# A change to a kernel

A Trainium2 kernel in raw Bass for eight cores. Each change is traced through the code before it is run; then its result is given, and at the end why.

## The inputs

From the reference program:

~~~python
kernel_name = 'mk_recurrent_d1_jaxref_2048_fd1d37'
def setup_inputs(seed: int = 0):
    np.random.seed(seed)
    _w = jnp.asarray
    def _L0_attn_setup():
        import jax, jax.numpy as jnp
        import numpy as np
        N_EMBD = 2048
        N_Q_HEAD = 16
        N_KV_HEADS = 4
        HEAD_SIZE = N_EMBD // N_Q_HEAD
        GROUP = N_Q_HEAD // N_KV_HEADS
        ROPE_BASE = 10000.0
        def apply_rope(x, seq_offset=0):
            B, H, T, D = x.shape
            half = D // 2
            inv_freq = 1.0 / ROPE_BASE ** (jnp.arange(0, half, dtype=jnp.float32) / half)
            pos = jnp.arange(seq_offset, seq_offset + T, dtype=jnp.float32)
            ang = pos[:, None] * inv_freq[None, :]
            cos = jnp.cos(ang)[None, None].astype(x.dtype)
            sin = jnp.sin(ang)[None, None].astype(x.dtype)
            x1, x2 = (x[..., :half], x[..., half:])
            return jnp.concatenate([x1 * cos - x2 * sin, x2 * cos + x1 * sin], axis=-1)
        key = jax.random.key(seed)
        k0, k1, k2, k3, k4 = jax.random.split(key, 5)
        B, T = (4, 2048)
        s = 1.0 / np.sqrt(N_EMBD)
        x = jax.random.normal(k0, (B, T, N_EMBD), dtype=jnp.float32)
        Wq = jax.random.normal(k1, (N_Q_HEAD * HEAD_SIZE, N_EMBD), dtype=jnp.float32) * s
        Wk = jax.random.normal(k2, (N_KV_HEADS * HEAD_SIZE, N_EMBD), dtype=jnp.float32) * s
        Wv = jax.random.normal(k3, (N_KV_HEADS * HEAD_SIZE, N_EMBD), dtype=jnp.float32) * s
        Wp = jax.random.normal(k4, (N_EMBD, N_Q_HEAD * HEAD_SIZE), dtype=jnp.float32) * s
        return {'x': x, 'Wq': Wq, 'Wk': Wk, 'Wv': Wv, 'Wp': Wp}
    _L0_attn_in = _L0_attn_setup()
    def _L0_ffn_setup():
        import jax, jax.numpy as jnp
        import numpy as np
        ZERO_POINT = 128.0
        def _dequant(wq, scale):
            return (wq.astype(jnp.float32) - ZERO_POINT) * scale[:, None]
        key = jax.random.key(seed)
        ks = jax.random.split(key, 7)
        H, I = (2048, 8192)
        B, S = (2, 2048)
        hidden_state = jax.random.normal(ks[0], (B, S, H), dtype=jnp.float32)
        gate_w = jax.random.randint(ks[1], (I, H), 0, 256, dtype=jnp.int32)
        up_w = jax.random.randint(ks[2], (I, H), 0, 256, dtype=jnp.int32)
        down_w = jax.random.randint(ks[3], (H, I), 0, 256, dtype=jnp.int32)
        gate_scale = jax.random.uniform(ks[4], (I,), dtype=jnp.float32) * 0.02
        up_scale = jax.random.uniform(ks[5], (I,), dtype=jnp.float32) * 0.02
        down_scale = jax.random.uniform(ks[6], (H,), dtype=jnp.float32) * 0.02
        return {'hidden_state': hidden_state, 'gate_w': gate_w, 'gate_scale': gate_scale, 'up_w': up_w, 'up_scale': up_scale, 'down_w': down_w, 'down_scale': down_scale}
    _L0_ffn_in = _L0_ffn_setup()
    _d = {
        "L0_attn_x": _L0_attn_in["x"],
        "L0_attn_Wq": _L0_attn_in["Wq"],
        "L0_attn_Wk": _L0_attn_in["Wk"],
        "L0_attn_Wv": _L0_attn_in["Wv"],
        "L0_attn_Wp": _L0_attn_in["Wp"],
        "L0_ffn_gate_w": _L0_ffn_in["gate_w"],
        "L0_ffn_gate_scale": _L0_ffn_in["gate_scale"],
        "L0_ffn_up_w": _L0_ffn_in["up_w"],
        "L0_ffn_up_scale": _L0_ffn_in["up_scale"],
        "L0_ffn_down_w": _L0_ffn_in["down_w"],
        "L0_ffn_down_scale": _L0_ffn_in["down_scale"],
    }
    _x0 = _d["L0_attn_x"]
    _d["L0_attn_x"] = jax.random.normal(jax.random.fold_in(jax.random.key(seed), 1), (8, 2048, 2048), dtype=_x0.dtype)
    del _x0
    return _d
~~~

## The kernel

This version passes the check below. Parts that the changes do not touch are left out, as marked.

~~~python
import numpy as np
from contextlib import ExitStack
import concourse.bass as bass
import concourse.mybir as mybir
from concourse.bass_utils import run_bass_kernel_spmd
from concourse.alu_op_type import AluOpType as OP
F32 = mybir.dt.float32
BF16 = mybir.dt.bfloat16
I32 = mybir.dt.int32
AF = mybir.ActivationFunctionType
AX = mybir.AxisListType.X
T = 2048
CD = 2048
FI = 8192
NT = 16
NCC = 16
NIC = 64
NU = 256
NP = NU // 2
SC = float(1.0 / np.sqrt(128.0))
KB = 1024
SEM_NAMES = (
    ["cst", "msk", "tab", "a_st", "a_mv", "a_sd", "a_rc", "a_mb", "a_xn", "a_tp", "a_ev",
     "kv_mm", "rp", "v_ev", "q_mm", "wv_ld", "prep", "t_sum", "kt_ld", "v_ld",
# ... lines 25 to 31 stand in the diff
    + [f"wq_ld{r}" for r in range(2)] + [f"w_ld{r}" for r in range(2)]
    + [f"qp_ld{r}" for r in range(2)] + [f"y_st{r}" for r in range(2)]
# ... lines 34 to 41 stand in the diff
    return g, tt, h4, 128 * (tt + 1)
def chunks(u):
    s = unit(u)[3]
# ... lines 45 to 50 left out
NS = 128
F16 = mybir.dt.float16
YORD = [0, 1, 2, 3]
CJOBS = ([(cb, jc) for cb in range(4) for jc in YORD[0:2]]
         + [(cb, jc) for jc in YORD[2:4] for cb in range(4)]
         + [(cb, jc) for cq in range(1, 4) for jc in YORD for cb in range(4 * cq, 4 * cq + 4)])
CBANK = [5, 7, 6, 0, 1, 2, 3, 4]
def y_last(jc):
    return max(p for p in range(NP) if unit(2 * p)[1] // 4 == jc)
def step(n):
    return n // 4, n // 2, n % 2, n % 4 >= 2
def early(n):
    return [] if n in (32, 64, 96) else [2 * n]
def late(n):
# ... lines 65 to 70 stand in the diff
    S = {n: es.enter_context(nc.semaphore(n)) for n in SEM_NAMES}
    def din(name, shape, dt):
        return nc.dram_tensor(name, shape, dt, kind="ExternalInput").ap()
    x_d = din("x", [T, CD], F32)
    xT_d = din("xT", [CD, T], F32)
# ... lines 76 to 81 left out
    dw_d = din("dw", [32, 128, 4096], I32)
# ... lines 83 to 85 left out
    cos_d = din("cost", [128, T], F32)
    sin_d = din("sint", [128, T], F32)
    idn_d = din("idn", [128, 128], BF16)
# ... lines 89 to 100 stand in the diff
    idh = small("idh_s", 128, F16)
    msk = small("msk_s", 128, BF16)
    gs_c = small("gs_c", 64)
# ... lines 104 to 109 stand in the diff
    rc = [small(f"rc{r}", 1) for r in range(4)]
    mb = [small(f"mb{r}", 1) for r in range(4)]
    nm2 = [small(f"nm2_{r}", 2) for r in range(4)]
    nm = [small(f"nm{r}", 1) for r in range(4)]
    ls2 = [small(f"ls2_{r}", 2) for r in range(4)]
    ls = [small(f"ls{r}", 1) for r in range(4)]
    rl = [small(f"rl{r}", 1) for r in range(4)]
    def at(name, kb, cols, dt):
        with ExitStack() as tmp:
            if kb:
                tmp.enter_context(nc.sbuf_tensor(f"pad_{name}", [128, int(kb * KB)],
                                                 mybir.dt.uint8))
            return tmp.enter_context(nc.sbuf_tensor(name, [128, cols], dt))
    def bank(name, b, n, dt=F32):
        with ExitStack() as tmp:
            if b:
                tmp.enter_context(nc.psum_tensor(f"pad_{name}", [128, 512 * b], F32))
            return tmp.enter_context(
                nc.psum_tensor(name, [128, (512 if dt == F32 else 1024) * n], dt))
# ... lines 129 to 151 left out
    ga = [at(f"ga{r}", 144 + 2 * r, 512, F32) for r in range(8)]
    KT = at("KT", 176, T, BF16)
    V = at("V", 180, NT * 128, BF16)
    s1 = [at(f"s1_{r}", 184 + 2 * r, 512, F32) for r in range(2)]
    s5 = at("s5", 188, 512, F32)
    rr = at("rr", 190, 512, F32)
    qq = at("qq", 192, 512, F32)
    hs = [at(f"hs{r}", (194, 195, 196, 197, 200, 202, 203, 204)[r], 512, BF16) for r in range(8)]
    qp = [at(f"qp{r}", 198 + r, 512, BF16) for r in range(2)]
    ys = [at(f"ys{r}", 201 + 0.5 * r, 256, BF16) for r in range(2)]
    wp = [at(f"wp{r}", (160, 164, 168, 172, 144, 148, 152, 156)[r], 2048, BF16)
# ... lines 163 to 174 stand in the diff
    o_ps = bank("o_ps", 4, 1)
    X_ps = bank("X_ps", 5, 1)
# ... lines 177 to 184 stand in the diff
        return YC[jc][:, hd * 512:hd * 512 + 512]
    def sync_program(e):
        for tt in range(NT):
# ... lines 188 to 193 left out
        for q in range(64):
            h, jc = q // 4, q % 4
            e.wait_ge(S["rp"], 4 * (16 + q + 1))
            e.dma_start(q_scr[h // 4, :, 4 * jc:4 * jc + 4, h % 4, :],
                        qst[jc][:].rearrange("p (a t) -> p a t", a=4)
                        ).then_inc(S[f"q_st{jc}"], 16)
# ... lines 200 to 207 left out
        for n in range(NS):
# ... lines 209 to 214 left out
            if n in (32, 64, 96):
                load_kt(e, n // 32)
# ... lines 217 to 232 stand in the diff
        store_y(e, NS - 1)
# ... lines 234 to 269 stand in the diff
            e.wait_ge(S["s_mm"], CH0[4 * (b - 1)])
        if b == 0:
# ... lines 272 to 283 left out
    def transpose_p(e, u):
        g, tt, h4, s = unit(u)
# ... lines 286 to 291 left out
                :, 0:tt + 1, (u % 2) * 128:(u % 2) * 128 + 128],
            E[u % 2][:, 0:s]).then_inc(S[f"tr{u % 4}"], 16)
# ... lines 294 to 326 stand in the diff
            e.wait_ge(S[f"xld{t}"], 16)
            e.dma_start(wk[j][:], wk_d[j]).then_inc(S[f"wk_ld{j}"], 16)
# ... lines 329 to 339 left out
        for n in range(NS):
# ... lines 341 to 353 left out
            e.tensor_tensor(qq[:], qq[:], s5[:], OP.add).then_inc(S["c22"], 1)
# ... lines 355 to 357 left out
        e.wait_ge(S["hh"], 4 * 64)
        e.wait_ge(S["c_mm"], 8)
# ... lines 360 to 379 stand in the diff
        e.dma_start(wq[h % 2][:], wq_d[h]).then_inc(S[f"wq_ld{h % 2}"], 16)
    def load_wp(e, cb):
        e.dma_start(wp[cb % 8][:], wp_d[cb]).then_inc(S[f"wp_ld{cb % 8}"], 16)
    def load_w(e, mt):
        e.dma_start(raw[mt % 2][:], (uw_d if mt % 2 else gw_d)[mt // 2]
                    ).then_inc(S[f"w_ld{mt % 2}"], 16)
    def t_sum(e, i, dst, x, y):
        if i > 1:
            e.wait_ge(S["t_sum"], i - 1)
        e.tensor_tensor(dst, x, y, OP.subtract).then_inc(S["t_sum"], 1)
# ... lines 390 to 409 left out
    def ln_tail(e, tt):
# ... lines 411 to 415 left out
        e.scalar_tensor_tensor(mb[tt % 4][:], mv[tt % 4][:, 0:1], -1.0, rc[tt % 4][:],
                               OP.mult, OP.mult).then_inc(S["a_mb"], 1)
    def rope(e, i, ps, jc, dst, scale):
        a, b = t1[i % 2], t2[i % 2]
        c0, c1 = jc * 512, jc * 512 + 512
        e.wait_ge(S[f"cos_ld{jc}"], 32)
        if i >= 2:
            e.wait_ge(S["rp"], 4 * (i - 1))
        e.scalar_tensor_tensor(a[:], ps[:], scale, cos_b[:, c0:c1], OP.mult, OP.mult
                               ).then_inc(S["rp"], 1)
        e.scalar_tensor_tensor(b[0:64, :], ps[64:128, :], scale, sin_b[64:128, c0:c1],
                               OP.mult, OP.mult).then_inc(S["rp"], 1)
        e.scalar_tensor_tensor(b[64:128, :], ps[0:64, :], scale, sin_b[0:64, c0:c1],
                               OP.mult, OP.mult).then_inc(S["rp"], 1)
        e.wait_ge(S["rp"], 4 * i + 3)
        e.tensor_tensor(dst, a[:], b[:], OP.add).then_inc(S["rp"], 1)
    def w_sub(e, mt):
        e.wait_ge(S[f"w_ld{mt % 2}"], 16 * (mt // 2 + 1))
        e.tensor_scalar(raw[mt % 2][:], raw[mt % 2][:], -128.0, None, OP.add
                        ).then_inc(S["w_sub"], 1)
    def w_sums(e, mt, first):
        w, z = raw[mt % 2], ws[mt % 2]
        a11, a12, a21, a22 = (w[:, i * 1024:i * 1024 + 1024] for i in range(4))
        z1, z2, z3, z4 = (z[:, i * 1024:i * 1024 + 1024] for i in range(4))
        e.wait_ge(S["w_sub"], mt + 1)
        if first:
            if mt >= 2:
                e.wait_ge(S["p3"], 2 * (mt - 1))
            e.tensor_tensor(z1, a21, a22, OP.add).then_inc(S["w_sum"], 1)
            e.wait_ge(S["w_sum"], 4 * mt + 1)
            e.tensor_tensor(z2, z1, a11, OP.subtract).then_inc(S["w_sum"], 1)
        else:
            e.tensor_tensor(z3, a11, a21, OP.subtract).then_inc(S["w_sum"], 1)
            e.wait_ge(S["w_sum"], 4 * mt + 2)
            e.tensor_tensor(z4, a12, z2, OP.subtract).then_inc(S["w_sum"], 1)
    def row_max(e, u):
# ... lines 452 to 459 left out
        if len(ch) == 2:
            e.wait_ge(S["mx"], CH0[u + 1])
            e.tensor_tensor(nm[u % 4][:], nm2[u % 4][:, 0:1], nm2[u % 4][:, 1:2],
                            OP.min).then_inc(S["nmin"], 1)
    def normalise(e, u):
        ch, s = chunks(u), unit(u)[3]
        e.wait_ge(S["ex"], CH0[u + 1])
        if len(ch) == 2:
            e.tensor_tensor(ls[u % 4][:], ls2[u % 4][:, 0:1], ls2[u % 4][:, 1:2],
                            OP.add).then_inc(S["lsum"], 1)
# ... lines 470 to 474 left out
        e.tensor_scalar(E[u % 2][:, 0:s], E[u % 2][:, 0:s], rl[u % 4][:], None,
                        OP.mult).then_inc(S["nrm"], 1)
    def h_part(e, n, i, src):
        k2, mt, half, up = step(n)
# ... lines 479 to 491 stand in the diff
            ln_tail(e, tt)
        for c in range(4):
# ... lines 494 to 522 left out
        for n in range(NS):
            k2, mt, half, up = step(n)
# ... lines 525 to 529 left out
            e.tensor_tensor(rr[:], Y_ps[:], s1[n % 2][:], OP.add).then_inc(S["r"], 1)
# ... lines 531 to 538 left out
            e.tensor_tensor(qq[:], Y_ps[:], s1[n % 2][:], OP.add).then_inc(S["q"], 1)
# ... lines 540 to 548 left out
            e.tensor_tensor(rr[:], Z_ps[:], rr[:], OP.add).then_inc(S["c12"], 1)
# ... lines 550 to 553 left out
            e.tensor_tensor(s1[n % 2][:], Y_ps[:], s1[n % 2][:], OP.add
                            ).then_inc(S["c21"], 1)
            if up:
                e.wait_ge(S["c12"], n + 1)
                h_part(e, n, 2, rr)
            if more:
                if half:
# ... lines 561 to 603 stand in the diff
            e.wait_ge(S["a_rc"], tt - 3)
        e.activation(sd[tt % 4][:], mv[tt % 4][:, 1:2], AF.Sqrt, bias=eps_c[:], scale=1.0
                     ).then_inc(S["a_sd"], 1)
    def ln_apply(e, tt):
# ... lines 608 to 610 left out
        e.activation(xnb[tt % 2][:], xr[tt % 4][:], AF.Identity, bias=mb[tt % 4][:],
                     scale=rc[tt % 4][:]).then_inc(S["a_xn"], 1)
    def xnT_evict(e, tt):
        e.wait_ge(S["a_tp"], tt + 1)
        e.activation(XC[tt // 4][:].rearrange("p (c t) -> p c t", c=NCC)[
                         :, :, (tt % 4) * 128:(tt % 4 + 1) * 128],
                     tp[tt % 2][:].rearrange("p (c t) -> p c t", c=NCC),
                     AF.Identity).then_inc(S["a_ev"], 1)
    def v_evict(e, tt):
# ... lines 620 to 623 left out
        e.activation(vst[i][:], jb[i][:], AF.Identity).then_inc(S["v_ev"], 1)
    def kv_store(e, c, i):
        e.wait_ge(S["rp"], 4 * (4 * c + i + 1))
# ... lines 627 to 637 left out
    def y_evict(e, p):
# ... lines 639 to 641 left out
        e.activation(ys[p % 2][:], o_ps[:, 0:256], AF.Identity).then_inc(S["y_ev"], 1)
    def exps(e, u):
# ... lines 644 to 652 left out
        for i, (a, b) in enumerate(ch):
            e.activation(E[u % 2][:, a:b], sc[(CH0[u] + i) % 2][:, 0:b - a], AF.Exp,
                         bias=nm[u % 4][:], accum_out=ls2[u % 4][:, i:i + 1]
                         ).then_inc(S["ex"], 1)
    def gate_part(e, n, i, src):
        k2, mt, half, up = step(n)
        if k2 >= 1:
            e.wait_ge(S["hh"], 4 * (2 * (k2 - 1) + half) + i + 1)
        k = 2 * k2 + h_place(i)[0]
        e.activation(ga[4 * half + i][:], src[:], AF.Silu, scale=gs_c[:, k:k + 1]
                     ).then_inc(S["ga"], 1)
    def scalar_program(e):
        e.dma_start(idh[:], idh_d).then_inc(S["cst"], 16)
        cos_load(e, 0)
        e.dma_start(gs_c[:], gs_d).then_inc(S["tab"], 16)
        e.dma_start(us_c[:], us_d).then_inc(S["tab"], 16)
# ... lines 669 to 675 stand in the diff
            if tt >= 1:
                xnT_evict(e, tt - 1)
# ... lines 678 to 680 left out
        for c in range(4):
            t0 = 4 * c + 4
            if t0 < NT:
                ln_sqrt(e, t0 + 1)
                xnT_evict(e, t0)
# ... lines 686 to 708 left out
        for n in range(NS):
            k2, mt, half, up = step(n)
# ... lines 711 to 713 left out
            e.activation(s1[n % 2][:], X_ps[:], AF.Identity).then_inc(S["s1"], 1)
# ... lines 715 to 720 left out
            e.activation(s5[:], Z_ps[:], AF.Identity).then_inc(S["s5"], 1)
# ... lines 722 to 738 left out
            if not up:
                e.wait_ge(S["c21"], n + 1)
                gate_part(e, n, 3, s1[n % 2])
        exps(e, 2 * NS - 1)
        y_evict(e, NP - 1)
        for j, (cb, jc) in enumerate(CJOBS):
# ... lines 745 to 768 stand in the diff
            e.wait_ge(S["a_ev"], tt - 1)
        for cc in range(NCC):
# ... lines 771 to 773 left out
    def rows_job(e, dst, w, jc, done):
        for cc in range(NCC):
            i = e.matmul(dst[:], w[:, cc * 128:(cc + 1) * 128], xcol(cc, jc * 512, 512),
                         start=(cc == 0), stop=(cc == NCC - 1))
        i.then_inc(done, 1)
# ... lines 779 to 786 left out
    def v_job(e, c, i):
        tt = 4 * c + i
        if tt == 0:
            e.wait_ge(S["wv_ld"], 64)
        e.wait_ge(S["rp"], 4 * tt + 3)
# ... lines 792 to 795 left out
    def product(e, ps, w, blk, x, first, done):
# ... lines 797 to 800 left out
        i.then_inc(done, 1)
    def scores(e, u):
        g, tt, h4, s = unit(u)
# ... lines 804 to 808 left out
        for i, (a, b) in enumerate(chunks(u)):
# ... lines 810 to 812 left out
            for c0 in range(a, b, 512):
                c1 = min(c0 + 512, b)
# ... lines 815 to 820 left out
    def pv(e, p):
        g, tt, h4, s = unit(2 * p)
# ... lines 823 to 834 left out
    def proj_job(e, j):
        cb, jc = CJOBS[j]
        e.wait_ge(S[f"wp_ld{cb % 8}"], 16 * (cb // 8 + 1))
        if cb == 0:
            e.wait_ge(S[f"yc_ld{jc}"], 16)
        if j >= 8:
            e.wait_ge(S["c_ev"], j - 7)
        elif j == 0:
            piece_read(e, NS - 1, 0)
        elif j == 1:
            e.wait_ge(S["c12"], NS)
        elif j == 2:
            e.wait_ge(S["c21"], NS)
        elif j <= 6:
            e.wait_ge(S["ex"], CH0[NU])
        else:
            e.wait_ge(S["y_ev"], NP)
        for hd in range(NCC):
# ... lines 853 to 866 stand in the diff
            x_transposes(e, tt)
        for c in range(4):
# ... lines 869 to 876 left out
        for q in range(64):
            h, jc = q // 4, q % 4
# ... lines 879 to 882 left out
            else:
                e.wait_ge(S["rp"], 4 * (16 + q - 4) + 3)
            rows_job(e, jb[q % 4], wq[h % 2], jc, S["q_mm"])
        e.wait_ge(S["rp"], 4 * 80)
        e.wait_ge(S["msk"], 32)
        for n in range(NS):
            k2, mt, half, up = step(n)
# ... lines 890 to 892 left out
            e.wait_ge(S["w_sub"], mt + 1)
# ... lines 894 to 896 left out
            e.wait_ge(S["w_sum"], 4 * mt + 2)
# ... lines 898 to 903 left out
            e.wait_ge(S["w_sum"], 4 * mt + 3)
# ... lines 905 to 908 left out
            e.wait_ge(S["w_sum"], 4 * mt + 4)
            e.wait_ge(S["s5"], n + 1)
            product(e, Z_ps, z, 3, x["B22"], False, S["p3"])
            e.wait_ge(S["q"], n + 1)
            product(e, Y_ps, w, 3, x["T4"], False, S["p4"])
# ... lines 914 to 916 left out
                scores(e, u)
        for j in range(64):
# ... lines 919 to 945 stand in the diff
            sync_program(e)
        @block.gpsimd
# ... lines 948 to 960 left out
def _consts():
# ... lines 962 to 968 left out
    idh = (ii == jj).astype(np.float16)
    msk = np.where(jj > ii, -1e30, 0.0).astype(ml_dtypes.bfloat16)
    return (np.ascontiguousarray(cos.astype(np.float32)),
            np.ascontiguousarray(sin.astype(np.float32)),
            np.ascontiguousarray(idn), np.ascontiguousarray(idh), np.ascontiguousarray(msk))
def _slabs(w, rows, dt):
    w = np.asarray(w, dt)
    o, i = w.shape
    w = w.reshape(o // rows, rows, i // 128, 128).transpose(0, 3, 2, 1)
    return np.ascontiguousarray(w).reshape(o // rows, 128, (i // 128) * rows)
# ... lines 979 to 987 stand in the diff
           L0_ffn_down_w, L0_ffn_down_scale):
    x = np.ascontiguousarray(np.asarray(L0_attn_x, dtype=np.float32))
    cosf, sinf, idn, idh, msk = _consts()
    common = {
        "wq": _slabs(L0_attn_Wq, 128, np.float32),
        "wk": _slabs(L0_attn_Wk, 128, np.float32),
        "wv": _slabs(L0_attn_Wv, 512, np.float32).reshape(128, 8192),
# ... lines 995 to 1001 stand in the diff
            np.asarray(L0_ffn_up_scale, np.float32).reshape(64, 128).T),
        "ds": np.ascontiguousarray(
            np.asarray(L0_ffn_down_scale, np.float32).reshape(16, 128).T),
        "cost": cosf, "sint": sinf, "idn": idn, "idh": idh, "msk": msk,
    }
    in_maps = [dict(common, x=np.ascontiguousarray(x[b]),
                    xT=np.ascontiguousarray(x[b].T)) for b in range(8)]
# ... lines 1009 to 1017 left out
~~~

## The check

Each version is built for the chip and then run in the instruction-level simulator with its race detector on. The run must end, and the outputs must be finite and agree with the reference within bounds. A version can fail by a data race, a semaphore race, a deadlock, NaN or inf, wrong values, a read of memory that it has not written, or a refusal by the build. The simulator fills memory that was never written with NaN and refuses most reads of bytes that still belong to an earlier tile.

## Change 1, to the kernel above

~~~diff
--- before.py
+++ after.py
@@ -25,7 +25,9 @@
      "p1", "p2", "p3", "p4", "p5", "p6", "p7", "w_sub", "w_sum",
      "s1", "s5", "r", "q", "c22", "c12", "c21", "ga", "hh",
      "s_mm", "pv_mm", "mx", "nmin", "ex", "lsum", "rcl", "nrm", "y_ev",
-     "c_mm", "c_ev", "d_mm", "d_grp", "d_sub", "e_g", "e_sg", "e_o"]
+     "h_t", "c_mm", "c_ev", "d_mm", "d_sub", "d_sum",
+     "d_y1", "d_xa", "d_x1", "d_z1", "d_y2", "d_x2", "d_z2", "d_y3",
+     "e_g", "e_sg", "e_o0", "e_o1"]
     + [f"xld{r}" for r in range(4)] + [f"wk_ld{r}" for r in range(4)]
     + [f"cos_ld{r}" for r in range(4)] + [f"q_st{r}" for r in range(4)]
     + [f"k_st{r}" for r in range(4)] + [f"v_st{r}" for r in range(4)]
@@ -34,8 +36,8 @@
     + [f"yc_ld{r}" for r in range(4)]
     + [f"tr{r}" for r in range(4)] + [f"h_st{r}" for r in range(8)]
     + [f"wp_ld{r}" for r in range(8)] + [f"s_st{r}" for r in range(4)]
-    + [f"hT_ld{r}" for r in range(8)] + [f"wd_ld{r}" for r in range(4)]
-    + [f"xs_ld{r}" for r in range(4)] + [f"o_st{r}" for r in range(4)]
+    + [f"tb_ld{r}" for r in range(11)] + [f"wd_ld{r}" for r in range(3)]
+    + [f"xs_ld{r}" for r in range(2)] + [f"o_st{r}" for r in range(4)]
 )
 def unit(u):
     g, tt, h4 = u // 64, (u % 64) // 4, u % 4
@@ -65,6 +67,19 @@
     return [2 * n, 2 * n + 1] if n in (32, 64, 96) else [2 * n + 1]
 def h_place(i):
     return ((0, 0), (1, 1), (0, 1), (1, 0))[i]
+ND = 64
+HBLK = {"T2": 0, "B11": 1, "T1": 2, "T3": 3, "B21": 4, "B22": 5, "T4": 6}
+HSLOT = {"B11": 0, "B22": 1, "B21": 3, "T1": 0, "T3": 2, "T2": 1, "T4": 3}
+NTB = 11
+def dstep(d):
+    return d // 32, (d // 8) % 4, d % 8
+PARTS = {d: [] for d in range(ND + 1)}
+for _i, _qs in enumerate([[0], [1], [2], [3], [4], [5], [6], [7, 8], [9, 10], [11, 12],
+                          [13, 14], [15]]):
+    PARTS[25 + _i] += [(0, _q) for _q in _qs]
+for _i, _qs in enumerate([[0, 1], [2], [3, 4], [5], [6, 7], [8], [9, 10],
+                          [11, 12, 13, 14, 15]]):
+    PARTS[57 + _i] += [(1, _q) for _q in _qs]
 def build_program():
     nc = bass.Bass("TRN2", target_bir_lowering=False)
     es = ExitStack()
@@ -89,12 +104,12 @@
     idh_d = din("idh", [128, 128], F16)
     msk_d = din("msk", [128, 128], BF16)
     out_d = nc.dram_tensor("out", [CD, T], F32, kind="ExternalOutput").ap()
-    h_scr = nc.dram_tensor("h_scr", [FI, T], BF16, kind="Internal").ap()
+    h_scr = nc.dram_tensor("h_scr", [2, 4, 7, 128, 4096], BF16, kind="Internal").ap()
     s_scr = nc.dram_tensor("s_scr", [CD, T], BF16, kind="Internal").ap()
     k_scr = nc.dram_tensor("k_scr", [4, 128, T], BF16, kind="Internal").ap()
     v_scr = nc.dram_tensor("v_scr", [4, 128, NT, 128], BF16, kind="Internal").ap()
     q_scr = nc.dram_tensor("q_scr", [4, 128, NT, 4, 128], BF16, kind="Internal").ap()
-    y_scr = nc.dram_tensor("y_scr", [4, 128, 16, 512], BF16, kind="Internal").ap()
+    y_scr = nc.dram_tensor("y_scr", [4, 16, 128, 512], BF16, kind="Internal").ap()
     def small(name, cols, dt=F32):
         return es.enter_context(nc.sbuf_tensor(name, [128, cols], dt))
     idn = small("idn_s", 128, BF16)
@@ -104,6 +119,7 @@
     us_c = small("us_c", 64)
     ds_c = small("ds_c", 16)
     eps_c = small("eps_c", 1)
+    zp_c = small("zp_c", 1)
     st = [small(f"st{r}", 24) for r in range(2)]
     mv = [small(f"mv{r}", 2) for r in range(4)]
     sd = [small(f"sd{r}", 1) for r in range(4)]
@@ -163,12 +179,14 @@
           for r in range(8)]
     sst = [at(f"sst{r}", 184 + r, 512, BF16) for r in range(4)]
     YC = [at(f"YC{c}", (64, 80, 32, 96)[YORD.index(c)], 8192, BF16) for c in range(4)]
-    hT = at("hT", 0, NIC * 1024, BF16)
-    wd = [at(f"wd{r}", (128, 140, 148, 156)[r], 4096, BF16) for r in range(4)]
-    xs = [at(f"xs{r}", 164 + 4 * r, 1024, F32) for r in range(4)]
-    sv = [at(f"sv{r}", 180 + 2 * r, 1024, BF16) for r in range(4)]
-    gg = [at(f"gg{r}", 188 + 2 * r, 512, F32) for r in range(4)]
-    oo = [at(f"oo{r}", 196 + 2 * r, 512, F32) for r in range(4)]
+    TR = [at(f"TR{r}", (0, 8, 16, 24, 48, 56, 112, 120, 196, 32, 40)[r], 4096, BF16)
+          for r in range(NTB)]
+    wd = [at(f"wd{r}", (128, 176, 160)[r], 4096, F16) for r in range(3)]
+    wz = [at(f"wz{r}", (136, 168)[r], 4096, F16) for r in range(2)]
+    acc = [at(f"acc{r}", 64 + 4 * r if r < 12 else 144 + 4 * (r - 12), 1024, F32)
+           for r in range(16)]
+    sv = [at(f"sv{r}", 184 + 2 * r, 1024, BF16) for r in range(2)]
+    xs = [at(f"xs{r}", 188 + 4 * r, 1024, F32) for r in range(2)]
     tp = [bank(f"tp{r}", 2 * r, 2, F16) for r in range(2)]
     jb = [bank(f"jb{r}", 4 + r, 1) for r in range(4)]
     sc = [bank(f"sc{r}", 2 * r, 2) for r in range(2)]
@@ -177,8 +195,9 @@
     Y_ps = bank("Y_ps", 6, 1)
     Z_ps = bank("Z_ps", 7, 1)
     c_ps = [bank(f"c_ps{r}", r, 1) for r in range(8)]
-    d_ps = [bank(f"d_ps{r}", r, 1) for r in range(8)]
-    hT3 = hT[:].rearrange("p (i t) -> p i t", i=NIC)
+    DY = [bank(f"DY{r}", (5, 0)[r], 1) for r in range(2)]
+    DX = [bank(f"DX{r}", (7, 1)[r], 1) for r in range(2)]
+    DZ = [bank(f"DZ{r}", (6, 2)[r], 1) for r in range(2)]
     def xcol(cc, t0, n):
         return XC[t0 // 512][:, cc * 512 + t0 % 512:cc * 512 + t0 % 512 + n]
     def y_col(hd, jc):
@@ -217,16 +236,19 @@
             if n >= 2:
                 store_y(e, n - 2)
             if n >= 1 and step(n - 1)[3]:
-                for i in range(4):
-                    store_h(e, n - 1, i)
+                for blk in ("B11", "B22", "B21"):
+                    store_h(e, n - 1, blk)
+            if n >= 5 and n % 4 in (1, 2):
+                for blk in ("T1", "T3", "T2", "T4"):
+                    store_h(e, n - 3, blk)
             if n in (32, 64, 96):
                 load_v(e, n // 32)
             if early(n):
                 transpose_p(e, 2 * n)
         transpose_p(e, 2 * NS - 1)
         store_y(e, NS - 2)
-        for i in range(4):
-            store_h(e, NS - 1, i)
+        for blk in ("B11", "B22", "B21"):
+            store_h(e, NS - 1, blk)
         e.wait_ge(S["p4"], NS)
         if y_last(YORD[2]) < NS - 1:
             load_yc(e, YORD[2])
@@ -234,36 +256,24 @@
         if y_last(YORD[2]) == NS - 1:
             load_yc(e, YORD[2])
         load_yc(e, YORD[3])
+        for n in (NS - 2, NS - 1):
+            for blk in ("T1", "T3", "T2", "T4"):
+                store_h(e, n, blk)
         for r in range(8):
-            e.wait_ge(S[f"h_st{r}"], 16 * 32)
+            e.wait_ge(S[f"h_st{r}"], 16 * (32 if r % 4 == 2 else 64))
         e.wait_ge(S["c_mm"], 16)
-        for ig in (0, 1, 3, 7):
-            load_hT(e, 0, ig)
-        e.wait_ge(S["c_mm"], 52)
-        load_hT(e, 0, 4)
-        e.wait_ge(S["c_mm"], 60)
-        load_hT(e, 0, 2)
-        load_hT(e, 0, 5)
+        for b in range(9):
+            load_tb(e, b)
         e.wait_ge(S["c_mm"], 64)
-        load_hT(e, 0, 6)
-        for r in range(4):
-            e.wait_ge(S[f"s_st{r}"], 16 * 16)
-        for n in range(8):
-            half, st4 = n // 4, n % 4
-            for hl in range(4):
-                hb = 4 * st4 + hl
-                if n > 0:
-                    e.wait_ge(S["e_o"], 8 * (n - 1) + 2 * hl + 2)
-                e.dma_start(xs[hl][:], xT_d[hb * 128:(hb + 1) * 128,
-                                            half * 1024:(half + 1) * 1024]
-                            ).then_inc(S[f"xs_ld{hl}"], 16)
-                e.dma_start(sv[hl][:], s_scr[hb * 128:(hb + 1) * 128,
-                                             half * 1024:(half + 1) * 1024]
-                            ).then_inc(S[f"xs_ld{hl}"], 16)
-            if n == 3:
-                for ig in range(8):
-                    piece_used(e, 24 + ig)
-                    load_hT(e, 1, ig)
+        for b in range(9, 56):
+            if b >= NTB:
+                ph, j = (b - NTB) // 7, (b - NTB) % 7
+                e.wait_ge(S["d_mm"], 7 * (8 * ph + 7) + j + 1)
+            load_tb(e, b)
+    def load_tb(e, b):
+        ph = b // 7
+        e.dma_start(TR[b % NTB][:], h_scr[ph // 4, ph % 4, b % 7]
+                    ).then_inc(S[f"tb_ld{b % NTB}"], 16)
     def load_qp(e, b):
         g, tt = b // 16, b % 16
         if b >= 2:
@@ -294,33 +304,26 @@
     def store_y(e, p):
         g, tt, h4, s = unit(2 * p)
         e.wait_ge(S["y_ev"], p + 1)
-        e.dma_start(y_scr[tt // 4, :, 4 * g + h4:4 * g + h4 + 2,
-                          (tt % 4) * 128:(tt % 4) * 128 + 128],
+        e.dma_start(y_scr[tt // 4, 4 * g + h4:4 * g + h4 + 2, :,
+                          (tt % 4) * 128:(tt % 4) * 128 + 128].rearrange("h p t -> p h t"),
                     ys[p % 2][:].rearrange("p (h t) -> p h t", h=2)
                     ).then_inc(S[f"y_st{p % 2}"], 16)
     def load_yc(e, jc):
         e.wait_ge(S["y_st0"], 16 * (y_last(jc) // 2 + 1))
         e.wait_ge(S["y_st1"], 16 * (y_last(jc) // 2 + 1))
-        e.dma_start(YC[jc][:], y_scr[jc].rearrange("p h t -> p (h t)")
+        e.dma_start(YC[jc][:].rearrange("p (h t) -> p h t", h=16),
+                    y_scr[jc].rearrange("h p t -> p h t")
                     ).then_inc(S[f"yc_ld{jc}"], 16)
-    def store_h(e, n, i):
+    def store_h(e, n, blk):
         k2, mt, half, up = step(n)
-        il, tl = h_place(i)
-        k, jc, b = 2 * k2 + il, 2 * half + tl, 2 * k2 + half
-        e.wait_ge(S["hh"], 4 * b + i + 1)
-        e.dma_start(h_scr[k * 128:(k + 1) * 128, jc * 512:(jc + 1) * 512],
+        b, i = 2 * k2 + half, HSLOT[blk]
+        if blk[0] == "B":
+            e.wait_ge(S["hh"], 4 * b + i + 1)
+        else:
+            e.wait_ge(S["h_t"], 4 * b + ("T1", "T3", "T2", "T4").index(blk) + 1)
+        kk = k2 % 8
+        e.dma_start(h_scr[half, k2 // 8, HBLK[blk], :, kk * 512:kk * 512 + 512],
                     hs[4 * half + i][:]).then_inc(S[f"h_st{4 * half + i}"], 16)
-    def piece_used(e, q):
-        n, ig = q // 8, q % 8
-        if ig < 7:
-            e.wait_ge(S["d_grp"], 7 * n + ig + 1)
-        else:
-            e.wait_ge(S["d_mm"], 8 * n + 8)
-    def load_hT(e, half, ig):
-        e.dma_start(hT3[:, 8 * ig:8 * ig + 8, :],
-                    h_scr[ig * 1024:(ig + 1) * 1024, half * 1024:(half + 1) * 1024]
-                    .rearrange("(i p) t -> p i t", p=128)
-                    ).then_inc(S[f"hT_ld{ig}"], 16)
     def gpsimd_program(e):
         for j in range(4):
             t = (1, 2, 3, 3)[j]
@@ -360,20 +363,54 @@
         for cb in range(4, 8):
             load_wp(e, cb)
         e.wait_ge(S["pv_mm"], NP)
-        e.dma_start(wd[0][:], dw_d[0]).then_inc(S["wd_ld0"], 16)
+        load_wd(e, 0)
         e.wait_ge(S["c_mm"], 16)
         for cb in range(8, 12):
             load_wp(e, cb)
+        load_wd(e, 1)
         e.wait_ge(S["c_mm"], 32)
         for cb in range(12, 16):
             load_wp(e, cb)
-        e.wait_ge(S["c_mm"], 64)
-        for q in range(1, 64):
-            if q >= 4:
-                piece_used(e, q - 4)
-            e.dma_start(wd[q % 4][:], dw_d[q % 32]).then_inc(S[f"wd_ld{q % 4}"], 16)
+        e.wait_ge(S["c_mm"], 48)
+        load_wd(e, 2)
+        for d in range(ND):
+            if 1 <= d and d + 2 < ND:
+                e.wait_ge(S["d_mm"], 7 * d)
+                load_wd(e, d + 2)
+            for half, q in PARTS[d + 1]:
+                load_xs(e, half, q)
+            for half, q in PARTS[d]:
+                if on_pool(half, q):
+                    add_x(e, half, q)
+        for half, q in PARTS[ND]:
+            if on_pool(half, q):
+                add_x(e, half, q)
         for r in range(4):
-            e.wait_ge(S[f"o_st{r}"], 16 * 16)
+            e.wait_ge(S[f"o_st{r}"], 16 * 8)
+    def load_wd(e, d):
+        e.dma_start(wd[d % 3][:], dw_d[d % 32]).then_inc(S[f"wd_ld{d % 3}"], 16)
+    def part_done(e, g):
+        e.wait_ge(S[f"e_o{g % 2}"], g // 2 + 1)
+    def load_xs(e, half, q):
+        g = 16 * half + q
+        if g >= 2:
+            part_done(e, g - 2)
+        else:
+            for r in range(4):
+                e.wait_ge(S[f"s_st{r}"], 16 * 16)
+        e.dma_start(xs[g % 2][:], xT_d[q * 128:(q + 1) * 128,
+                                       half * 1024:(half + 1) * 1024]
+                    ).then_inc(S[f"xs_ld{g % 2}"], 16)
+        e.dma_start(sv[g % 2][:], s_scr[q * 128:(q + 1) * 128,
+                                        half * 1024:(half + 1) * 1024]
+                    ).then_inc(S[f"xs_ld{g % 2}"], 16)
+    def on_pool(half, q):
+        return half == 1 and q % 2 == 1
+    def add_x(e, half, q):
+        g = 16 * half + q
+        e.wait_ge(S["e_sg"], g + 1)
+        e.tensor_tensor(acc[q][:], acc[q][:], xs[g % 2][:], OP.add
+                        ).then_inc(S[f"e_o{g % 2}"], 1)
     def load_wq(e, h):
         if h >= 2:
             e.wait_ge(S["q_mm"], 4 * (h - 1))
@@ -479,13 +516,29 @@
         b, k = 2 * k2 + half, 2 * k2 + h_place(i)[0]
         e.wait_ge(S["ga"], 4 * b + i + 1)
         if k2 >= 1:
-            e.wait_ge(S[f"h_st{4 * half + i}"], 16 * k2)
+            e.wait_ge(S[f"h_st{4 * half + i}"], 16 * k2 * (1 if i == 2 else 2))
         e.scalar_tensor_tensor(hs[4 * half + i][:], src[:], us_c[:, k:k + 1], ga[4 * half + i][:],
                                OP.mult, OP.mult).then_inc(S["hh"], 1)
+    def h_diffs(e, n):
+        k2, mt, half, up = step(n)
+        b = 2 * k2 + half
+        b11, b22, b12, b21 = (hs[4 * half + i] for i in range(4))
+        e.wait_ge(S["hh"], 4 * b + 4)
+        e.wait_ge(S[f"h_st{4 * half}"], 16 * (2 * k2 + 1))
+        e.tensor_tensor(b11[:], b12[:], b11[:], OP.subtract).then_inc(S["h_t"], 1)
+        e.wait_ge(S["h_t"], 4 * b + 1)
+        e.tensor_tensor(b12[:], b22[:], b12[:], OP.subtract).then_inc(S["h_t"], 1)
+        e.wait_ge(S["h_t"], 4 * b + 2)
+        e.wait_ge(S[f"h_st{4 * half + 1}"], 16 * (2 * k2 + 1))
+        e.tensor_tensor(b22[:], b22[:], b11[:], OP.subtract).then_inc(S["h_t"], 1)
+        e.wait_ge(S["h_t"], 4 * b + 3)
+        e.wait_ge(S[f"h_st{4 * half + 3}"], 16 * (2 * k2 + 1))
+        e.tensor_tensor(b21[:], b21[:], b22[:], OP.subtract).then_inc(S["h_t"], 1)
     def piece_read(e, n, i):
         k2, mt, half, up = step(n)
         e.wait_ge(S["hh" if up else "ga"], 4 * (2 * k2 + half) + i + 1)
     def vector_program(e):
+        e.memset(zp_c[:], -128.0).then_inc(S["prep"], 1)
         e.memset(eps_c[:], 1e-5).then_inc(S["prep"], 1)
         for tt in range(5):
             ln_head(e, tt)
@@ -561,43 +614,99 @@
                     w_sums(e, mt + 1, False)
                 else:
                     w_sub(e, mt + 1)
+            if n >= 4 and n % 4 < 2:
+                h_diffs(e, n - 2)
+            if n == NS - 1:
+                h_diffs(e, n - 1)
             for u in late(n):
                 row_max(e, u)
             if up:
                 e.wait_ge(S["c21"], n + 1)
                 h_part(e, n, 3, s1[n % 2])
         normalise(e, 2 * NS - 1)
+        h_diffs(e, NS - 1)
         for j, (cb, jc) in enumerate(CJOBS):
             e.wait_ge(S["c_mm"], j + 1)
             if j >= 4:
                 e.wait_ge(S[f"s_st{j % 4}"], 16 * (j // 4))
             e.tensor_copy(sst[j % 4][:], c_ps[CBANK[j % 8]][:]).then_inc(S["c_ev"], 1)
             if j == 60:
-                sub_d(e, 0)
-        sub_d(e, 1)
-        for q in range(64):
-            n, ig = q // 8, q % 8
-            if q + 2 < 64:
-                sub_d(e, q + 2)
-            if ig == 7:
-                for b in range(8):
-                    combine(e, 8 * n + b)
-    def sub_d(e, q):
-        e.wait_ge(S[f"wd_ld{q % 4}"], 16 * (q // 4 + 1))
-        e.tensor_scalar(wd[q % 4][:], wd[q % 4][:], -128.0, None, OP.add
-                        ).then_inc(S["d_sub"], 1)
-    def combine(e, i):
-        n, b = i // 8, i % 8
-        hl, jl = b // 2, b % 2
-        e.wait_ge(S["e_g"], i + 1)
-        e.wait_ge(S[f"xs_ld{hl}"], 32 * (n + 1))
-        if i >= 4:
-            e.wait_ge(S[f"o_st{i % 4}"], 16 * (i // 4))
-        e.tensor_tensor(oo[i % 4][:], gg[i % 4][:], sv[hl][:, jl * 512:jl * 512 + 512],
-                        OP.mult).then_inc(S["e_sg"], 1)
-        e.wait_ge(S["e_sg"], i + 1)
-        e.tensor_tensor(oo[i % 4][:], oo[i % 4][:], xs[hl][:, jl * 512:jl * 512 + 512],
-                        OP.add).then_inc(S["e_o"], 1)
+                d_sums(e, 0, True)
+                d_sums(e, 0, False)
+        for d in range(ND):
+            half, ph, rp = dstep(d)
+            c1, c2 = acc[2 * rp], acc[2 * rp + 1]
+            y, x, z = DY[d % 2], DX[d % 2], DZ[d % 2]
+            if ph:
+                e.wait_ge(S["d_mm"], 7 * d + 1)
+                e.wait_ge(S["d_z2"], d - 7)
+                e.tensor_tensor(c1[:, 512:1024], y[:], c1[:, 512:1024], OP.add
+                                ).then_inc(S["d_y1"], 1)
+            e.wait_ge(S["d_mm"], 7 * d + 2)
+            e.wait_ge(S["d_y1"], d + 1)
+            e.tensor_tensor(c1[:, 512:1024], x[:], c1[:, 512:1024], OP.add
+                            ).then_inc(S["d_xa"], 1)
+            if ph:
+                e.wait_ge(S["d_y2"], d - 7)
+                e.wait_ge(S["d_y3"], d - 7)
+                e.tensor_tensor(c2[:].rearrange("p (b t) -> p b t", b=2),
+                                x[:, None, :].to_broadcast([128, 2, 512]),
+                                c2[:].rearrange("p (b t) -> p b t", b=2), OP.add
+                                ).then_inc(S["d_x1"], 1)
+            e.wait_ge(S["d_mm"], 7 * d + 3)
+            e.wait_ge(S["d_x1"], d + 1)
+            e.tensor_tensor(c2[:, 512:1024], z[:], c2[:, 512:1024], OP.add
+                            ).then_inc(S["d_z1"], 1)
+            e.wait_ge(S["d_mm"], 7 * d + 4)
+            e.wait_ge(S["d_z1"], d + 1)
+            e.tensor_tensor(c2[:, 512:1024], y[:], c2[:, 512:1024], OP.add
+                            ).then_inc(S["d_y2"], 1)
+            if d + 1 < ND:
+                d_sums(e, d + 1, True)
+            if ph:
+                e.wait_ge(S["d_mm"], 7 * d + 5)
+                e.wait_ge(S["d_x2"], d - 7)
+                e.tensor_tensor(c1[:, 0:512], x[:], c1[:, 0:512], OP.add
+                                ).then_inc(S["d_x2"], 1)
+            if d + 1 < ND:
+                d_sums(e, d + 1, False)
+            e.wait_ge(S["d_mm"], 7 * d + 6)
+            e.wait_ge(S["d_xa"], d + 1)
+            e.tensor_tensor(c1[:, 512:1024], z[:], c1[:, 512:1024], OP.add
+                            ).then_inc(S["d_z2"], 1)
+            e.wait_ge(S["d_mm"], 7 * d + 7)
+            e.wait_ge(S["d_x1"], d + 1)
+            e.tensor_tensor(c2[:, 0:512], y[:], c2[:, 0:512], OP.add
+                            ).then_inc(S["d_y3"], 1)
+            for part in PARTS[d]:
+                combine(e, *part)
+        for part in PARTS[ND]:
+            combine(e, *part)
+    def d_sums(e, d, first):
+        w, z = wd[d % 3], wz[d % 2]
+        a11, a12, a21, a22 = (w[:, i * 1024:i * 1024 + 1024] for i in range(4))
+        z1, z2, z3, z4 = (z[:, i * 1024:i * 1024 + 1024] for i in range(4))
+        e.wait_ge(S["d_sub"], d + 1)
+        if first:
+            if d >= 2:
+                e.wait_ge(S["d_mm"], 7 * (d - 2) + 6)
+            elif d == 1:
+                e.wait_ge(S["c_mm"], 64)
+            e.tensor_tensor(z1, a21, a22, OP.add).then_inc(S["d_sum"], 1)
+            e.wait_ge(S["d_sum"], 4 * d + 1)
+            e.tensor_tensor(z2, z1, a11, OP.subtract).then_inc(S["d_sum"], 1)
+        else:
+            e.tensor_tensor(z3, a11, a21, OP.subtract).then_inc(S["d_sum"], 1)
+            e.wait_ge(S["d_sum"], 4 * d + 2)
+            e.tensor_tensor(z4, a12, z2, OP.subtract).then_inc(S["d_sum"], 1)
+    def combine(e, half, q):
+        g = 16 * half + q
+        e.wait_ge(S["e_g"], g + 1)
+        e.wait_ge(S[f"xs_ld{g % 2}"], 32 * (g // 2 + 1))
+        e.tensor_tensor(acc[q][:], acc[q][:], sv[g % 2][:], OP.mult
+                        ).then_inc(S["e_sg"], 1)
+        if not on_pool(half, q):
+            add_x(e, half, q)
     def ln_sqrt(e, tt):
         e.wait_ge(S["a_mv"], tt + 1)
         if tt >= 4:
@@ -669,7 +778,7 @@
         e.dma_start(ds_c[:], ds_d).then_inc(S["tab"], 16)
         e.dma_start(idn[:], idn_d).then_inc(S["msk"], 16)
         e.dma_start(msk[:], msk_d).then_inc(S["msk"], 16)
-        e.wait_ge(S["prep"], 1)
+        e.wait_ge(S["prep"], 2)
         for tt in range(4):
             ln_sqrt(e, tt)
             ln_apply(e, tt)
@@ -745,24 +854,53 @@
             e.wait_ge(S["c_ev"], j + 1)
             e.dma_start(s_scr[cb * 128:(cb + 1) * 128, jc * 512:(jc + 1) * 512],
                         sst[j % 4][:]).then_inc(S[f"s_st{j % 4}"], 16)
-        for i in range(64):
-            n, b = i // 8, i % 8
-            hb = 4 * (n % 4) + b // 2
-            e.wait_ge(S["d_mm"], i + 1)
-            if i >= 4:
-                e.wait_ge(S["e_sg"], i - 3)
-            e.activation(gg[i % 4][:], d_ps[b][:], AF.Silu, scale=ds_c[:, hb:hb + 1]
+            if j == 48:
+                sub_d(e, 0)
+        for d in range(ND):
+            half, ph, rp = dstep(d)
+            c1, c2 = acc[2 * rp], acc[2 * rp + 1]
+            y, x = DY[d % 2], DX[d % 2]
+            if ph == 0:
+                e.wait_ge(S["d_mm"], 7 * d + 1)
+                if half:
+                    e.wait_ge(S[f"o_st{2 * rp % 4}"], 16 * (2 * rp // 4 + 1))
+                e.activation(c1[:, 512:1024], y[:], AF.Identity).then_inc(S["d_y1"], 1)
+                e.wait_ge(S["d_mm"], 7 * d + 2)
+                if half:
+                    e.wait_ge(S[f"o_st{(2 * rp + 1) % 4}"], 16 * ((2 * rp + 1) // 4 + 1))
+                e.activation(c2[:].rearrange("p (b t) -> p b t", b=2),
+                             x[:, None, :].to_broadcast([128, 2, 512]), AF.Identity
+                             ).then_inc(S["d_x1"], 1)
+            if d >= 1 and dstep(d - 1)[1] == 3:
+                silus(e, d - 1)
+            if d + 1 < ND:
+                sub_d(e, d + 1)
+            if ph == 0:
+                e.wait_ge(S["d_mm"], 7 * d + 5)
+                e.activation(c1[:, 0:512], x[:], AF.Identity).then_inc(S["d_x2"], 1)
+            if d >= 1:
+                for part in PARTS[d - 1]:
+                    out_store(e, *part)
+        silus(e, ND - 1)
+        for part in PARTS[ND - 1] + PARTS[ND]:
+            out_store(e, *part)
+    def sub_d(e, d):
+        e.wait_ge(S[f"wd_ld{d % 3}"], 16 * (d // 3 + 1))
+        e.activation(wd[d % 3][:], wd[d % 3][:], AF.Identity, bias=zp_c[:], scale=1.0
+                     ).then_inc(S["d_sub"], 1)
+    def silus(e, d):
+        half, ph, rp = dstep(d)
+        for i, done in ((0, ("d_x2", "d_z2")), (1, ("d_y2", "d_y3"))):
+            q = 2 * rp + i
+            for sem in done:
+                e.wait_ge(S[sem], d + 1)
+            e.activation(acc[q][:], acc[q][:], AF.Silu, scale=ds_c[:, q:q + 1]
                          ).then_inc(S["e_g"], 1)
-            if i >= 2:
-                out_store(e, i - 2)
-        out_store(e, 62)
-        out_store(e, 63)
-    def out_store(e, i):
-        n, b = i // 8, i % 8
-        hb, t0 = 4 * (n % 4) + b // 2, (n // 4) * 1024 + (b % 2) * 512
-        e.wait_ge(S["e_o"], i + 1)
-        e.dma_start(out_d[hb * 128:(hb + 1) * 128, t0:t0 + 512], oo[i % 4][:]
-                    ).then_inc(S[f"o_st{i % 4}"], 16)
+    def out_store(e, half, q):
+        g = 16 * half + q
+        part_done(e, g)
+        e.dma_start(out_d[q * 128:(q + 1) * 128, half * 1024:(half + 1) * 1024], acc[q][:]
+                    ).then_inc(S[f"o_st{g % 4}"], 16)
     def x_transposes(e, tt):
         e.wait_ge(S["a_xn"], tt + 1)
         if tt >= 2:
@@ -853,14 +991,20 @@
             m = e.matmul(c_ps[CBANK[j % 8]][:], wp[cb % 8][:, hd * 128:(hd + 1) * 128],
                          y_col(hd, jc), start=(hd == 0), stop=(hd == NCC - 1))
         m.then_inc(S["c_mm"], 1)
-    def down_mm(e, q, il, b):
-        n, ig = q // 8, q % 8
-        hl, jl = b // 2, b % 2
-        ic = 8 * ig + il
-        return e.matmul(d_ps[b][:], wd[q % 4][:, il * 512 + hl * 128:
-                                              il * 512 + hl * 128 + 128],
-                        hT[:, ic * 1024 + jl * 512:ic * 1024 + jl * 512 + 512],
-                        start=(ic == 0), stop=(ic == NIC - 1))
+    def down_product(e, d, ps, w, blk, h, first):
+        tb = 7 * (d // 8) + HBLK[h]
+        if d % 8 == 0:
+            e.wait_ge(S[f"tb_ld{tb % NTB}"], 16 * (tb // NTB + 1))
+        for kk in range(8):
+            i = e.matmul(ps[:], w[:, blk * 1024 + kk * 128:blk * 1024 + kk * 128 + 128],
+                         TR[tb % NTB][:, kk * 512:kk * 512 + 512],
+                         start=(first and kk == 0), stop=(kk == 7), skip_group_check=True)
+        i.then_inc(S["d_mm"], 1)
+    def bank_free(e, d, sem, b):
+        if d >= 2:
+            e.wait_ge(S[sem], d - 1)
+        else:
+            e.wait_ge(S["c_ev"], 57 + 3 * d + b)
     def tensor_program(e):
         e.wait_ge(S["cst"], 16)
         for tt in range(4):
@@ -919,27 +1063,27 @@
             if j == 3:
                 pv(e, NP - 1)
             proj_job(e, j)
-        for q in range(64):
-            n, ig = q // 8, q % 8
-            e.wait_ge(S["d_sub"], q + 1)
-            e.wait_ge(S[f"hT_ld{ig}"], 16 * (n // 4 + 1))
-            if ig in (0, 7):
-                for b in range(8):
-                    if ig == 0 and n == 0:
-                        e.wait_ge(S["c_ev"], 56 + CBANK.index(b) + 1)
-                    elif ig == 0:
-                        e.wait_ge(S["e_g"], 8 * (n - 1) + b + 1)
-                    for il in range(8):
-                        m = down_mm(e, q, il, b)
-                    if ig == 7:
-                        m.then_inc(S["d_mm"], 1)
-                if ig == 0:
-                    m.then_inc(S["d_grp"], 1)
-            else:
-                for il in range(8):
-                    for b in range(8):
-                        m = down_mm(e, q, il, b)
-                m.then_inc(S["d_grp"], 1)
+        for d in range(ND):
+            w, z = wd[d % 3], wz[d % 2]
+            y, x, zp = DY[d % 2], DX[d % 2], DZ[d % 2]
+            e.wait_ge(S["d_sum"], 4 * d + 2)
+            bank_free(e, d, "d_y3", 0)
+            down_product(e, d, y, z, 1, "T2", True)
+            bank_free(e, d, "d_x2", 1)
+            down_product(e, d, x, w, 0, "B11", True)
+            bank_free(e, d, "d_z2", 2)
+            down_product(e, d, zp, z, 0, "T1", True)
+            e.wait_ge(S["d_sum"], 4 * d + 3)
+            e.wait_ge(S["d_y1"], d + 1)
+            down_product(e, d, y, z, 2, "T3", False)
+            e.wait_ge(S["d_xa"], d + 1)
+            e.wait_ge(S["d_x1"], d + 1)
+            down_product(e, d, x, w, 1, "B21", False)
+            e.wait_ge(S["d_sum"], 4 * d + 4)
+            e.wait_ge(S["d_z1"], d + 1)
+            down_product(e, d, zp, z, 3, "B22", False)
+            e.wait_ge(S["d_y2"], d + 1)
+            down_product(e, d, y, w, 3, "T4", False)
     with nc.Block() as block:
         @block.sync
         def _(e):
@@ -979,9 +1123,9 @@
 def _pairs(w):
     w = np.asarray(w, np.int32).reshape(32, 2, 128, 2, 8, 128).transpose(0, 5, 1, 3, 4, 2)
     return np.ascontiguousarray(w).reshape(32, 128, 4096)
-def _pieces(w):
-    w = np.asarray(w, np.int32).reshape(4, 512, 8, 8, 128).transpose(0, 2, 4, 3, 1)
-    return np.ascontiguousarray(w).reshape(32, 128, 4096)
+def _down(w):
+    w = np.asarray(w, np.int32).reshape(8, 2, 128, 4, 8, 2, 128)
+    return np.ascontiguousarray(w.transpose(3, 0, 6, 1, 5, 4, 2)).reshape(32, 128, 4096)
 _NC_CACHE = [None]
 def kernel(L0_attn_x, L0_attn_Wq, L0_attn_Wk, L0_attn_Wv, L0_attn_Wp,
            L0_ffn_gate_w, L0_ffn_gate_scale, L0_ffn_up_w, L0_ffn_up_scale,
@@ -995,7 +1139,7 @@
         "wp": _slabs(L0_attn_Wp, 128, np.float32),
         "gw": _pairs(L0_ffn_gate_w),
         "uw": _pairs(L0_ffn_up_w),
-        "dw": _pieces(L0_ffn_down_w),
+        "dw": _down(L0_ffn_down_w),
         "gs": np.ascontiguousarray(
             np.asarray(L0_ffn_gate_scale, np.float32).reshape(64, 128).T),
         "us": np.ascontiguousarray(
~~~

### Trace

1. The diff, in order.
- Semaphores: `h_t`, the `d_*` family, `e_o0/e_o1`, `tb_ld0..10`, three `wd_ld` and two `xs_ld` come in; `d_grp`, `hT_ld` and `e_o` go.
- `HBLK`, `HSLOT`, `dstep` and `PARTS` are new schedule tables.
- `h_scr` becomes [2,4,7,128,4096], and `y_scr` is re-laid head first.
- SBUF: `zp_c`, `TR`, `wd`/`wz` (F16), `acc`, `sv` and `xs`.
- PSUM: `DY` in banks 5/0, `DX` in 7/1, `DZ` in 6/2.
- Sync: stores of B and T blocks, and loads of 56 T/B blocks.
- Pool: `load_wd`, `load_xs` and some `add_x`.
- Vector: `h_diffs`, `d_sums`, accumulation into `acc`, `combine`.
- Scalar: first-phase copies, `sub_d`, `silus`, `out_store`.
- Tensor: seven products per step d, 64 steps.
- Host: `_down` replaces `_pieces`.

2. Algebra. `_down` gives (ph, rp, p, o, il, kk, r), so the 1024-column blocks are a11, a12, a21, a22. `d_sums` gives S1=a21+a22, S2=S1-a11, S3=a11-a21, S4=a12-S2. `h_diffs` leaves T1=b12-b11 in slot 0, T3=b22-b12 in slot 2, T2=b22-T1 in slot 1 and b21-T2 in slot 3, as `HSLOT` states. Bank y holds S2T2, then +S3T3, then +a22(b21-T2); x holds P1, then P1+P2; z holds P5, then P5+P3. c1[512:] receives P6+P1+P5+P3, c2[512:] P1+P5+P6+P7, c2[0:512] P1 plus the final y, and c1[0:512] the final x. All four are right. Integers up to 512 are exact in fp16.

3. SBUF. `TR` covers 0-32, 48-64, 112-128, 196-204 and 32-48 KiB; `acc` 64-112 and 144-160; `wd` 128, 176 and 160; `wz` 136 and 168; `sv` 184-188; `xs` 188-196. None overlap. The highest end, 204 KiB, is below the 205 of `hs7`, and `zp_c` adds one column. Does `wd[2]` hit live `wp[0..1]`? It loads at `c_mm` 48, after cb 8 and 9. `wz[1]` waits for `c_mm` 64. `TR[9..10]` over `YC[2]` also wait for 64. `TR[8]` over `ys` follows `load_yc(e, YORD[3])`, which waited for all 64 stores on each `y_st`. The earlier owner of 136-144 stands in left-out lines.

4. `h_scr` hazards. Slot 0 stores B11, and `h_diffs` waits `h_st` 16*(2k2+1) before overwriting; slot 2 has only T3, hence the factor 1 in `h_part`. Final counts are 64 and 32, matching `16 * (32 if r % 4 == 2 else 64)`. Loads of `TR` come after those waits. Block b=11 reuses slot 0 at `d_mm` 7*7+1=50, which is product T2 of d=7, its last reader. Use order equals `HBLK` order.

5. PSUM handover. At d=0 the waits on `c_ev` 57, 58, 59 release banks 5, 7, 6; at d=1, 60, 61, 62 release 0, 1, 2. These match `CBANK`. At d>=2, `d_y3`, `d_x2` and `d_z2` at d-1 cover the last readers at d-2. Second products wait for `d_y1`, for `d_xa` with `d_x1`, and for `d_z1`, so PE never writes under a reader.

6. Two readers of bank x in phase 0. At d=0 Scalar issues `d_x1`, reading `x` after `d_mm` 2. Vector issues `d_xa`, also reading `x`, after `d_mm` 2 and `d_y1` 1. Nothing orders those two reads of bank 7. The Trainium skill's PSUM page says a ScalarE read and a VectorE read of one bank and quadrant at once also collide. No bytes are written by either, so it is not a race over values, but it is an exposed conflict if the check counts two reads.

7. Semaphores incremented by two engines. `d_x2` is Scalar's for d 0..7 and 32..39, and Vector's for 8..31 and 40..63. Can Vector's d=8 increment precede Scalar's d=7? Before it, Vector runs `d_sums(e, 9, True)`, waiting `d_sub` 10, which Scalar issues after its d=7 copy; ordered. At 31 to 32, PE waits `d_sum` 131, made after Vector's d=31 `d_x2`, before `d_mm` 229. `d_y1` and `d_x1` are ordered by Vector's and PE's own waits. `e_o1` passes from Vector (g=15) to Pool (g=17) through `e_sg` 18.

8. `xs` ring. `load_xs` for g waits `part_done(g-2)`, so each `xs_ld` sum of 32 belongs to one pair. `sv` over `sst` waits all `s_st`. This closes.

9. Output stores. The removed `combine` waited `o_st{i % 4}` before the next store on that semaphore could become ready; the new `add_x` and `out_store` wait on no `o_st`. `PARTS[25]` is q=0, stored on Scalar in iteration 26 with `o_st0`. `PARTS[29]` is q=4, stored in iteration 30, again with `o_st0`. The first wait on `o_st0` comes in iteration 32: `e.wait_ge(S[f"o_st{2 * rp % 4}"], 16 * (2 * rp // 4 + 1))`, which is 16 for rp=0.

10. Is q=0's completion ordered before q=4's issue by another path? Nothing but `o_st0` observes that DMA; `part_done(4)` waits only on `e_o0`, an arithmetic count. So both may be in flight when 16 is awaited, and the value may reach 32. The Trainium skill's DMA page says completion is not FIFO per issuing engine, and that two DMAs in flight sharing one semaphore can satisfy the first's count with the second's increments. The wait guards Scalar's overwrite of `acc[0]`.

11. The same repeats: q=1 (iteration 27) and q=5 (iteration 31) before the wait for `o_st1` 16 at d=32; q=2 and q=6 before d=33; at d=34, q=4's wait for `o_st0` 32 meets q=8's store from iteration 33. q=3 at d=33 is clean, since q=7 is issued after that wait.

12. Progress. `out_store` waits for `combine` and `add_x` at steps behind it, and q=15 is stored in iteration 37, ahead of d=39's need. No cycle appears.

13. Forecast. Numbers, layouts and most orderings hold. Two weak places remain: the unordered double read of `DX`, which is early but read-only, and the `o_st` waits, which increments of two unordered stores can meet in every program order. The latter fits a semaphore race directly and is ranked first; the bank conflict is second. A pass would need the check to treat stores of one queue as completing in order.

Verdict before the run: it fails with a semaphore race (chance of passing: 40 in 100).

### Result

The version failed with a data race.

~~~text
PsumBankConflict: PSUM bank conflict (core 0): DVE READ(DX0) and the earlier Activation READ(DX0) both use PSUM bank 7, partitions 0-31, and nothing orders them: the earlier instruction is Activation instruction #1203 and engine DVE is only synchronized with Activation instructions through #1202.
Prior Instruction I-16440 : ACT Activation out=[dt.float32@acc1_set:[[1024, 128], [1, 1024]]] in=[dt.float32@DX0_set:[[512, 128], [0, 2], [1, 512]], 0, 1, 0] func=ActivationFunctionType.Identity  update:S[d_x1]++1
Current Instruction I-10897 : DVE TensorTensor out=[dt.float32@acc0_set+512:[[1024, 128], [1, 512]]] in=[dt.float32@DX0_set:[[512, 128], [1, 512]], dt.float32@acc0_set+512:[[1024, 128], [1, 512]]] op=AluOpType.add  update:S[d_xa]++1
~~~

## Trying a fix

Step 6 found it: Activation #1203 (I-16440, `d_x1`) and DVE I-10897 (`d_xa`) both read `DX0`, bank 7, unordered. A phase-0 wait on `d_x1` supplies the order. Two later faults are mended too: step 9's shared `o_st` counts, and Pool waiting at d=59 for its own later `add_x`.

~~~diff
--- before.py
+++ after.py
@@ -380,10 +380,5 @@
             for half, q in PARTS[d + 1]:
                 load_xs(e, half, q)
-            for half, q in PARTS[d]:
-                if on_pool(half, q):
-                    add_x(e, half, q)
-        for half, q in PARTS[ND]:
-            if on_pool(half, q):
-                add_x(e, half, q)
+        add_x(e, 1, 15)
         for r in range(4):
             e.wait_ge(S[f"o_st{r}"], 16 * 8)
@@ -395,4 +390,6 @@
         g = 16 * half + q
         if g >= 2:
+            if q >= 2 and on_pool(half, q - 2):
+                add_x(e, half, q - 2)
             part_done(e, g - 2)
         else:
@@ -645,4 +642,6 @@
             e.wait_ge(S["d_mm"], 7 * d + 2)
             e.wait_ge(S["d_y1"], d + 1)
+            if ph == 0:
+                e.wait_ge(S["d_x1"], d + 1)
             e.tensor_tensor(c1[:, 512:1024], x[:], c1[:, 512:1024], OP.add
                             ).then_inc(S["d_xa"], 1)
@@ -900,4 +899,6 @@
         g = 16 * half + q
         part_done(e, g)
+        if g >= 4:
+            e.wait_ge(S[f"o_st{g % 4}"], 16 * (g // 4))
         e.dma_start(out_d[q * 128:(q + 1) * 128, half * 1024:(half + 1) * 1024], acc[q][:]
                     ).then_inc(S[f"o_st{g % 4}"], 16)
~~~

Scalar's copy needs nothing from Vector's `d_xa`, so the bank wait adds no cycle. Pool now adds q=1, 3, ... 13 just before loading q+2, and q=15 last; previously the q=5 load needed `e_o1` at 10, which only Pool's later q=3 add supplies. Each output store now follows its predecessor on that semaphore, so step 9's counts are unambiguous. Left-out lines and numerical bounds remain the risk. Chance of passing: 80 in 100.

The patched version passed the check.

The pass confirms the patched version as a whole. It was not run on a chip, and no hunk ran alone, so the Pool reordering and the store wait are not proven singly. The bank wait cures the reported conflict by ordering the two `x` reads. The store wait allows one unfinished store per `o_st`. Pool's q=1 add moves from d=57 to d=58.

## Why change 1 failed

The rule that decides the case is that two engines on one PSUM bank and quadrant need an order even when both only read. The Trainium skill's PSUM page measured ScalarE reads against VectorE reads colliding on every execute, with an error and mostly wrong data. At d = 0 both reads become ready once `d_y1` is done and `d_mm` has reached `7 * d + 2`, so a chip would be harmed whenever they overlap. Before the change, Scalar's Silu alone read the `d_ps` banks of the down projection. For `ph` above 0, both reads are Vector's own.

The Pool fault has its own rule: an engine runs its queue in order, so a wait for a count that only its own later instruction supplies never ends. The stores need the rule of step 10. A later store's increment is safe when it is ordered after the wait or after the increments that the wait counts, and the old lines gave it neither order.

The trace in hindsight. Step 6 found the exact pair, then hedged it with "if the check counts two reads". Its "not a race over values" does not make the pair harmless: colliding readers mostly get wrong data. Step 13 called it "read-only" and ranked it behind the stores, although the pair arises at d = 0, long before the `o_st` waits at d = 32.

Step 12, "No cycle appears", is false. At d = 59 Pool runs `load_xs` for `PARTS[60]`, q = 5, g = 21. It waits through `part_done(e, g - 2)` for the count that g = 19 makes. But q = 3 of half 1 is `on_pool`, and its `add_x` comes later in the same Pool iteration. No run showed this deadlock, since the conflict stopped the failing version first. The patched version adds g before it loads g + 2. Step 13's "Two weak places remain" is therefore false, and what its last sentence asks for a pass is not enough: even if the check took the stores of one queue as completing in order, the bank conflict and this deadlock would remain.

The store fault of steps 9 to 11 recounts correctly but was not reported. The `o_st` wait in `out_store` removes it from the patched version.

To carry over. When a change lets two engines access one PSUM bank and quadrant, two reads included, look for a wait that orders the accesses. When Pool both loads a ring and frees its slots, check that each load comes after the Pool add it waits for.
